# A change to a kernel

A Trainium2 kernel in Tile. Each change is traced through the code before it is run; then its result is given, and at the end why.

## The inputs

The reference program's inputs, by name, type and shape:

~~~text
x: float32 [8, 64, 128, 128]
L0_conv_w: float32 [64, 64, 3, 3]
L0_conv_b: float32 [64]
L1_conv_coef: float32 [64, 8]
L1_conv_scale_base: float32 [64]
L1_conv_scale_sp: float32 [64]
L1_conv_bias: float32 [64]
L2_conv_dw_w: float32 [256, 1, 3, 3]
L2_conv_dw_b: float32 [256]
L2_conv_pw_w: float32 [256, 256, 1, 1]
L2_conv_pw_b: float32 [256]
L2_conv_cv_w: float32 [256, 256, 3, 3]
L2_conv_cv_b: float32 [256]
L3_conv_embed_weight: float32 [512, 64]
~~~

## The kernel

This version passes the check below. Parts that the changes do not touch are left out, as marked.

~~~python
from collections import defaultdict, deque
from contextlib import ExitStack
from itertools import chain, count
import numpy as np
import concourse.bacc as bacc
import concourse.bass as bass
import concourse.tile as tile
from concourse import mybir
from concourse.bass_utils import run_bass_kernel_spmd
from concourse.masks import make_identity
F32 = mybir.dt.float32
U32 = mybir.dt.uint32
# ... lines 13 to 16 left out
PSUM = bass.MemoryType.PSUM
P = 128
C = 64
H = W = 128
R = 16
NCH = H // R
RA = 32
HW2 = H // 2
NE = 512
NK = 8
NQ = 6
# ... lines 28 to 30 left out
NG = 4
M = 16
OG = C // M
NCH_0 = H // RA
NP = NCH_0 * OG
# ... lines 36 to 42 stand in the diff
NT = 9 - FIRST_MAX
TAPS = 9 * M
TOTALS = range(52, 84, 2)
ABS, MAX, FUSED, SUM = 3.602, 2.263, 4.4, 1.717
LATENCY = 0.15
MERGE, SETTLED, UNSETTLED = 12.5, 5.0, 9.0
COSTS = {
    "layer1_beside.magnitude": {"ACT": 1.12},
    "layer1_beside.ramp_on_act": {"ACT": 1.03},
    "layer1_beside.ramp": {"DVE": 0.72},
    "layer1_beside.square": {"ACT": 0.95},
    "layer1_beside.cube": {"DVE": 1.13},
    "layer1_beside.silu": {"ACT": 1.12},
    "layer1_beside.base": {"PE": 2.0},
    "layer1_beside.products": {"PE": 3.8},
    "layer1_beside.right": {"DVE": 1.19},
    "layer1_beside.total": {"DVE": 2.33},
    "layer2_beside.scales": {"DVE": 0.3},
    "layer2_beside.halo": {"DVE": 0.4},
    "layer2_beside.columns": {"DVE": 0.7},
# ... lines 63 to 72 stand in the diff
    "layer3_beside.take_squares": {"DVE": 0.15},
    "layer3_beside.products": {"PE": 1.19, "ACT": 1.24},
    "layer3_beside.nearest": {"DVE": 2.95},
    "layer3_beside.transpose": {"PE": 0.75},
    "layer3_beside.add": {"DVE": 0.63},
    "layer0.pad": {"DVE": 2.8},
    "layer0.sum_channels": {"PE": 0.8},
    "layer0.take_sums": {"ACT": 0.6},
    "layer0.linear": {"PE": 2.04},
    "layer0.relu": {"ACT": 1.05},
    "tile_stats": {"DVE": 0.6},
}
HAAR = ((1, 1, 1, 1), (1, 1, -1, -1), (1, -1, 1, -1), (1, -1, -1, 1))
GN_EPS = 1e-5
class Net:
    def __init__(self, ctx, tc, x, w0, b0, coef, sbase, ssp, bias1, dw_w, dw_b, pw_w, pw_b, cv_w, cv_b, embed, out):
# ... lines 89 to 94 left out
        self.dram = ctx.enter_context(tc.tile_pool(name="dram", bufs=1, space=bass.MemoryType.DRAM))
        self.const = ctx.enter_context(tc.tile_pool(name="const", bufs=1))
        self.small = ctx.enter_context(tc.tile_pool(name="small", bufs=2))
        self.s_of = [self.dram.tile([2, RA + 2, W + 2], F32, name=f"s{n}_dram") for n in range(2)]
        self.x_of = {n: self.dram.tile([P, H * W], F32, name=f"x{n}_dram") for n in (1, 2)}
        self.x0_of = [self.dram.tile([P, H * W], F32, name=f"x0{n}_dram") for n in range(2)]
        self.first = ctx.enter_context(ExitStack())
        self.x0 = self.first.enter_context(tc.tile_pool(name="x0", bufs=1)).tile([P, (RA + 2) * (W + 2)], F32, name="x0")
# ... lines 103 to 105 left out
    def setup(self, w0, b0, coef, sbase, ssp, bias1, dw_w, dw_b, pw_w, pw_b, cv_w, cv_b, embed):
# ... lines 107 to 112 left out
        for base, mult, step in ((0, 1, -2), (1, -1, 2)):
# ... lines 114 to 153 left out
        with tc.tile_pool(name="setup", bufs=1) as sp, tc.tile_pool(name="setup_ps", bufs=2, space=PSUM) as pp:
# ... lines 155 to 210 left out
            cs = sp.tile([P, 2, NQ], F32, name="cs")
# ... lines 212 to 234 left out
            for ab in range(2):
                for pos in range(4):
                    for kk in range(2):
                        half = 0.5 * HAAR[2 * ab + kk][pos]
# ... lines 239 to 247 left out
            with nc.allow_non_contiguous_dma("weights, once"):
                for i in range(2):
                    rows = slice(i * C, (i + 1) * C)
                    nc.sync.dma_start(out=self.dww[rows], in_=dw_w.rearrange("(c k) one kh kw -> c k (one kh kw)", k=4))
                    nc.sync.dma_start(out=self.dwb[rows], in_=dw_b.rearrange("(c k) -> c k", k=4))
                for ab in range(2):
                    for kk in range(2):
                        k = 2 * ab + kk
                        rows = slice(kk * C, (kk + 1) * C)
                        nc.sync.dma_start(out=pwn[rows, ab, :], in_=pwv[k])
                        nc.sync.dma_start(out=cvn[rows, ab, :, :], in_=cvv[k])
                        for n, b in enumerate((pw_b, cv_b)):
                            bv = b.rearrange("(c k one) -> k c one", k=4, one=1)
                            nc.sync.dma_start(out=b2[rows, n, ab : ab + 1], in_=bv[k])
            cvt = sp.tile([P, 2, 9, 2, P], F32, name="cvt")
            for oab in range(2):
                for iab in range(2):
                    wv = cvn[:, oab, :, :].rearrange("p (c k) t -> p k c t", k=4)
                    for tap in range(9):
                        src = sp.tile([P, 2, C], F32, name="wsrc", tag="wsrc", bufs=3)
                        nc.vector.tensor_copy(src, wv[:, 2 * iab : 2 * iab + 2, :, tap])
                        tp = pp.tile([P, P], F32, name="tp", tag="tp")
                        nc.tensor.transpose(tp, src.rearrange("p k c -> p (k c)"), ident)
                        nc.scalar.copy(cvt[:, iab, tap, oab, :], tp)
            w2 = sp.tile([P, 4, 9, 2, P], F32, name="w2")
            for k in range(4):
# ... lines 274 to 277 left out
                for n in range(5):
                    taps = slice(2 * n, min(2 * n + 2, 9))
                    width = 2 * P * (taps.stop - taps.start)
                    wp = pp.tile([P, NE], F32, name="wp", tag="ep")
                    for iab in range(2):
# ... lines 283 to 290 stand in the diff
                g = [w2[:, k, 3 * dj : 3 * dj + 3].rearrange("p d o n -> p o d n") for dj in range(3)]
                nc.scalar.copy(u[:, :, 0], g[0])
                nc.scalar.copy(u[:, :, 3], g[2])
                nc.vector.tensor_tensor(u[:, :, 1], g[0], g[2], ALU.add)
                nc.vector.tensor_tensor(u[:, :, 2], u[:, :, 1], g[1], ALU.subtract)
                nc.vector.tensor_tensor(u[:, :, 1], u[:, :, 1], g[1], ALU.add)
                nc.vector.tensor_scalar(u[:, :, 1:3], u[:, :, 1:3], 0.5, None, ALU.mult)
                for o in range(2):
                    nc.sync.dma_start(out=self.u2_dram[:, o, :, k], in_=u[:, o])
# ... lines 300 to 305 left out
            gp = pp.tile([P, NE], F32, name="gp", tag="ep")
# ... lines 307 to 310 left out
            self.gam = ct([P, 2, P], "gam")
            nc.scalar.copy(self.gam.rearrange("p o n -> p (o n)"), gp[:, 0 : 2 * P])
            self.b2c = ct([P, 2], "b2c")
            for oab in range(2):
                bp = pp.tile([P, 1], F32, name="bp", tag="tp")
                nc.tensor.matmul(bp, self.gam[0:C, oab, :], ones[:, 0:1], start=True, stop=True)
                nc.vector.tensor_tensor(self.b2c[:, oab : oab + 1], bp, b2[:, 1, oab : oab + 1], ALU.add)
# ... lines 318 to 321 left out
            emb = sp.tile([P, 2, NE], F32, name="emb")
            for q in range(4):
                tp = pp.tile([P, P], F32, name="tp", tag="tp")
                nc.tensor.transpose(tp, en[:, q, :, :].rearrange("p i c -> p (i c)"), ident)
                nc.scalar.copy(emb[:, 0, q * P : (q + 1) * P], tp)
            esq = sp.tile([C, NE], F32, name="esq")
            nc.vector.tensor_tensor(esq, emb[0:C, 0], emb[0:C, 0], ALU.mult)
            ep = pp.tile([P, NE], F32, name="ep", tag="ep")
# ... lines 330 to 335 left out
    def edge(self):
        nc = self.nc
        G = R // 2
# ... lines 339 to 342 left out
        one = ct([P, 9], "tap_one")
        for t in range(9):
            nc.vector.tensor_scalar(one[:, t : t + 1], iota, float(t), -1.0, ALU.is_equal, ALU.mult)
        self.edge_c = ct([P, G, 2], "edge_c")
        self.edge_r = [ct([P, HW2], f"edge_r{n}") for n in range(2)]
        for n in range(2):
            column = [3 * 2 * n + di for di in range(3)]
            row = [dj * 3 + 2 * n for dj in range(3)]
# ... lines 351 to 357 left out
        self.edge_cm = ct([P, G], "edge_cm")
        nc.vector.tensor_scalar(self.edge_cm, self.edge_c[:, :, 1], -1.0, None, ALU.mult)
        self.edge_rm = [ct([P, HW2 // 2], f"edge_rm{n}") for n in range(2)]
# ... lines 361 to 366 left out
    def raw_norm(self, pair, mr):
        stats = self.stats_tile("later")
        with self.tc.tile_pool(name="raw", bufs=2) as pool:
# ... lines 370 to 375 left out
        with self.tc.tile_pool(name="raw_ps", bufs=1, space=PSUM) as pp:
# ... lines 377 to 381 left out
    def spend(self, what, times=1):
        for engine, us in COSTS.get(what, {}).items():
            self.clock[engine] += us * times
    def tile_stats(self, stats, n, t):
        self.spend("tile_stats", t.shape[1] // NE)
        for q in range(t.shape[1] // NE):
            self.nc.vector.bn_stats(stats[:, n + q, :], t[:, q * NE : (q + 1) * NE])
    def chunk_stats(self, stats, j):
        self.tile_stats(stats, 4 * j, self.x[j].rearrange("p r w -> p (r w)"))
    def group_norm(self, stats, by_tile=False):
        with self.tc.tile_pool(name="gn_ps", bufs=1, space=PSUM) as pp:
# ... lines 393 to 396 left out
    def group_norm_steps(self, stats, mr, pp, by_tile=False, tag="gn"):
# ... lines 398 to 406 left out
        if by_tile:
# ... lines 408 to 417 left out
            for i in range(2):
                for o in range(OG):
                    at = i * C + M * (o - o % 2)
                    half = self.reorder[:, i, M * (1 - o % 2) : M * (3 - o % 2)]
# ... lines 422 to 446 left out
    def load_chunk(self, pair, j, buf):
# ... lines 448 to 455 left out
        lo, hi, at = self.chunk_rows(xp, j)
        nc.sync.dma_start(out=at, in_=self.x_dram[pair][:, lo * W : hi * W].rearrange("p (r w) -> p r w", w=W))
        return xp
    def chunk_rows(self, xp, j):
        lo, hi = max(j * RA - 1, 0), min((j + 1) * RA + 1, H)
        return lo, hi, xp[:, lo - j * RA + 1 : hi - j * RA + 1, 1 : W + 1]
    def pad_first(self, mr):
        at = self.chunk_rows(self.x0.rearrange("p (r w) -> p r w", w=W + 2), 0)[2]
        self.normalize(at, at, mr)
    def layer0(self, pairs, mrs, stats, policy, totals, counts, steps):
        nc, tc = self.nc, self.tc
        NL = 2 * NG * NT
        bufs, merge_free, after, behind_1, behind_2, early = policy
# ... lines 469 to 471 left out
        with ExitStack() as ctx:
            bp = ctx.enter_context(tc.tile_pool(name="l0_bufs", bufs=1))
            sp = ctx.enter_context(tc.tile_pool(name="l0", bufs=1))
            pp = ctx.enter_context(tc.tile_pool(name="l0_ps", bufs=1, space=PSUM))
            ctx.enter_context(tc.manual_schedule(engines={ET.PE, ET.Activation, ET.DVE, ET.Pool}))
            number = count()
            free = [(0.0, next(number), bp.tile([P, RA * W], F32, name=f"buf{n}")) for n in range(bufs)]
            free.append((0.0, next(number), bp.tile([P, PADDED], F32, name="wide")))
            waiting, held, xps, pss, sums, sxs, sts, ys, lins, xr = [], {}, {}, {}, {}, {}, {}, {}, {}, []
            def banks(p):
                return pp.tile([P, 2, NE], F32, name=f"ps{p % 2}", tag=f"ps{p % 2}")
            def is_wide(buf):
                return buf.shape[1] == PADDED
            def release(at, buf):
                if waiting and is_wide(buf):
                    j = waiting.pop()
# ... lines 488 to 490 left out
                else:
                    free.append((at, next(number), buf))
            def load(j):
                waiting.append(j)
# ... lines 495 to 499 left out
            def pad(j):
                at = self.chunk_rows(xps[j], j % NCH_0)[2]
                self.normalize(at, at, mrs[pairs[0] + j // NCH_0])
                padded[j] = clock["DVE"] + LATENCY
# ... lines 504 to 506 left out
                for q in range(NG):
                    r = 3 * (NG * h + q)
                    if r < RA + 2:
                        yield q, r, min(3, RA + 2 - r)
            def sum_channels(j, h):
                ps = sums[j, h] = banks(OG * j + 1)[:, h % 2, 0 : 3 * (W + 2)]
# ... lines 513 to 519 stand in the diff
                        nc.scalar.copy(t[0 : 2 * M * (last + 1)], sums[j, h][0 : 2 * M * (last + 1)])
                    elif n < 3:
                        at = slice(2 * M * q, 2 * M * (q + 1))
                        nc.scalar.copy(t[at, 0 : n * (W + 2)], sums[j, h][at, 0 : n * (W + 2)])
                for q, r, n in sum_rows(h):
                    nc.sync.dma_start(out=self.s_of[j % 2][:, r : r + n, :].rearrange("i r w -> i (r w)"), in_=t[2 * M * q : 2 * M * q + 2, 0 : n * (W + 2)])
            def shift(j, t):
# ... lines 527 to 531 left out
                        v = self.s_of[j % 2][i, RA // 2 * q + t // 3 : RA // 2 * (q + 1) + t // 3, t % 3 : t % 3 + W]
                        nc.sync.dma_start(out=sts[j][at : at + NG, q], in_=v.rearrange("(g r) w -> g r w", g=NG))
            def load_lin(p):
                lins[p] = sp.tile([NL, P], F32, name="lin")
                nc.sync.dma_start(out=lins[p], in_=self.lin_dram[:, TOTALS.index(n_abs[p])])
            def linear(p):
# ... lines 538 to 544 stand in the diff
                j, o = divmod(p % NP, OG)
                for g in range(NG):
                    for i in range(2):
                        d = dram[i * C + M * o : i * C + M * (o + 1), j * RA * W : (j + 1) * RA * W]
                        yield slice(2 * M * g + M * i, 2 * M * g + M * (i + 1)), d.rearrange("m (q g n) -> m q g n", q=2, g=NG)[:, :, g, :]
            def residual(p, n):
                at, d = list(by_tile(self.x_dram[pairs[p // NP]], p))[n]
                if p + 1 < n_passes:
                    nc.gpsimd.dma_start(out=ys[p][at], in_=d, accum_op=ALU.add)
                    return
                if n == 0:
                    xr.append(take(True)[1][:, 0 : 2 * NE].rearrange("p (q n) -> p q n", q=2))
                nc.sync.dma_start(out=xr[0][at], in_=d)
            def finish(p):
                pair = pairs[p // NP]
                j, o = divmod(p % NP, OG)
                if p + 1 == n_passes:
                    nc.vector.tensor_tensor(ys[p], ys[p], xr[0], ALU.add)
                if pair not in stats:
                    stats[pair] = self.stats_tile("first")
                self.tile_stats(stats[pair], NCH * 4 // OG * o + 2 * j, ys[p].rearrange("p q n -> p (q n)"))
                for at, d in by_tile(self.x0_of[pair % 2], p):
                    nc.sync.dma_start(out=d, in_=ys[p][at])
            def step():
                next(steps, None)
            chores = []
            def at(taps, f, *a):
                chores.append((taps, len(chores), f, a))
            for p in range(n_passes):
                begin, j = TAPS * p, p // OG
                if p % OG == 0:
                    if p:
# ... lines 577 to 588 stand in the diff
                end = begin + TAPS
                if p + 1 < n_passes:
                    at(end + 2, relu, p)
                    for n in range(8):
                        at(end + 6 + 2 * n, residual, p, n)
# ... lines 594 to 606 left out
            blocked = {"ACT": 0.0, "DVE": 0.0}
            done, at_pass = 0, {"ACT": 0, "DVE": 0}
# ... lines 609 to 612 left out
            def open_pass(p, engine):
                other = "DVE" if engine == "ACT" else "ACT"
# ... lines 615 to 619 left out
                left[p] = {"ACT": deque(), "DVE": deque()}
                for m in range(M):
                    k = n // M + (m < n % M)
                    left[p]["ACT"].append(deque((m, t) for t in range(k)))
                    left[p]["DVE"].append(deque((m, t) for t in range(k, 9)))
# ... lines 625 to 640 left out
            def take(narrow=False):
# ... lines 642 to 644 left out
            def maxima(p, ts, narrow=False):
                o = p % OG
                since, buf = take(narrow)
                ab = buf[:, 0 : RA * W].rearrange("p (r w) -> p r w", w=W)
# ... lines 649 to 653 left out
            while done < TAPS * n_passes or chores:
# ... lines 655 to 663 left out
                if ready:
                    first = min(ready, key=lambda tile: tile[0])
# ... lines 666 to 674 left out
                if engine == "PE":
                    made.remove(first)
                    _, p, m, kind, span, buf, ab, other = first
# ... lines 678 to 692 left out
                if engine == "ACT":
                    _, buf = take()
                    ab = buf[:, 0 : RA * W].rearrange("p (r w) -> p r w", w=W)
# ... lines 696 to 702 left out
                behind = clock["PE"] - start + SUM * sum(1 for tile in made if tile[0] < start + FUSED)
                to_come = TAPS * (p + 1) - done
                if len(ts) >= 2 and len(free) >= merge_free and merges <= start + 2 * MAX and to_come > 24:
                    m, w, buf, ab = maxima(p, ts, True)
# ... lines 707 to 713 left out
                m, w, buf, ab = maxima(p, ts)
# ... lines 715 to 725 left out
    def load_twice(self, n, pool):
        N = R * W // 2
# ... lines 728 to 739 left out
    def layer1(self, mr, stats):
        nc, tc = self.nc, self.tc
        N = R * W // 2
        images = [slice(i * C, (i + 1) * C) for i in range(2)]
        with ExitStack() as ctx:
# ... lines 745 to 747 left out
            pp = ctx.enter_context(tc.tile_pool(name="l1_ps", bufs=2, space=PSUM))
# ... lines 749 to 823 left out
    def layer2(self, stats_in, stats):
        nc, tc = self.nc, self.tc
        S = HW2
        G = R // 2
        KS = (1, 2, 3, 0)
        taps = [(di, dj, dj * 3 + di) for di in range(3) for dj in range(3)]
        images = [slice(i * C, (i + 1) * C) for i in range(2)]
        engines = {ET.PE, ET.Activation, ET.DVE, ET.Pool}
        with ExitStack() as ctx:
            sp = ctx.enter_context(tc.tile_pool(name="l2", bufs=1))
            ctx.enter_context(tc.manual_schedule(engines=engines))
            sub = sp.tile([P, 4, G + 3, S + 2], F32, name="sub")
            dws_of = [sp.tile([P, 4, G + 2, S + 2], F32, name=f"dw{n}") for n in range(2)]
# ... lines 837 to 840 left out
            inner = slice(1, S + 1)
# ... lines 842 to 860 left out
            with tc.tile_pool(name="gn_ps", bufs=1, space=PSUM) as pg:
# ... lines 862 to 872 left out
            pi = ctx.enter_context(tc.tile_pool(name="l2_pi", bufs=2, space=PSUM))
# ... lines 874 to 883 left out
            def rows_of(j):
                return (1, G + 1) if j == 0 else (2, G - 1 if j == NCH - 1 else G)
# ... lines 886 to 911 left out
            def products(j, oab, pairs, n, k):
                sides = {0: (slice(0, G), 0, self.edge_c[:, :, 0]), 3: (slice(0, G), S // 2 - 1, self.edge_cm)}
                u2 = sp.tile([P, 2, 3, P], F32, name="u2", tag="u2", bufs=8)
                nc.sync.dma_start(out=u2, in_=self.u2_dram[:, oab, 2 * n : 2 * n + 2, k])
                for q in range(2):
                    m = 2 * n + q
                    ps = pairs[n][:, :, q]
                    for di in range(3):
                        for i, rows in enumerate(images):
                            opens = k == KS[0] and q == 0 and di == 0
                            closes = k == KS[3] and q == 1 and di == 2
                            nc.tensor.matmul(ps[:, i], u2[rows, q, di, :], vs[j][rows, k, m, di : di + G, :], start=opens, stop=closes)
                        if k == KS[0] and di == 0 and m in sides:
                            ends = [sides[m]]
                            for c, at in ((0, 0), (NCH - 1, G - 1)):
                                if j == c:
                                    e = self.edge_rm[at > 0] if m else self.edge_r[at > 0][:, 0:S:2]
                                    ends.append((at, slice(0, S // 2), e))
                            for r, c, e in ends:
                                for i, rows in enumerate(images):
                                    nc.tensor.matmul(ps[:, i, r, c], self.gam[rows, oab, :], e[rows], start=False, stop=False)
# ... lines 933 to 955 left out
            def add(j, py, pos):
                v = self.x[j].rearrange("p (r a) (w b) -> p r a w b", a=2, b=2)[:, :, pos // 2, :, pos % 2]
                nc.vector.tensor_tensor(v, v, py, ALU.add)
            def two_inverses(j, gs, at):
                pys = {}
                for pos in at:
                    pys[pos] = pi.tile([P, G, S], F32, name="py")
# ... lines 963 to 979 left out
            for j in range(NCH):
# ... lines 981 to 989 left out
                if late:
                    pys = two_inverses(*late, (0, 1))
                gs = [take(pairs, 0)]
# ... lines 993 to 998 left out
                if late:
                    pys = two_inverses(*late, (2, 3))
# ... lines 1001 to 1008 left out
            j, gs = late
            both = pp.tile([P, 2, 2, G, S // 2], F32, name="m").rearrange("p a b r c -> p a (b r c)")
            pys = [pi.tile([P, G, S], F32, name="py") for _ in range(2)]
# ... lines 1012 to 1018 left out
    def layer3(self, stats_in, pair):
# ... lines 1020 to 1022 left out
        with ExitStack() as ctx:
# ... lines 1024 to 1029 left out
            pd = ctx.enter_context(tc.tile_pool(name="l3_pd", bufs=5, space=PSUM))
            px_pool = ctx.enter_context(tc.tile_pool(name="l3_px", bufs=1, space=PSUM))
            pq = ctx.enter_context(tc.tile_pool(name="l3_pq", bufs=2, space=PSUM))
            shift = sp.tile([P, 1], F32, name="shift", bufs=1)
            nc.vector.tensor_scalar(shift, mr[:, 0:1], mr[:, 1:2], -1.0, ALU.mult, ALU.mult)
            xns, sqs, pxs, xsqs, gs = {}, {}, {}, {}, {}
# ... lines 1036 to 1051 left out
            def nearest(j, r):
                g = gs[j, r] = tp.tile([P, 2, C], F32, name="g", bufs=LATE + 6)
                nds, pss = [], []
                for img in range(2):
                    rows = slice(img * C, (img + 1) * C)
                    ps = pd.tile([P, NE], F32, name="ps")
# ... lines 1058 to 1077 left out
            def add(j, r):
                q = pq.tile([P, 4, W], F32, name="q", tag="q")
                v = self.x[j][:, r : r + 4, :]
                nc.tensor.matmul(q, self.ident, v, start=True, stop=False)
                for n in range(4):
                    nc.tensor.matmul(q[:, n, :], gs.pop((j, r + n)).rearrange("p i c -> p (i c)"), self.ident, start=False, stop=n == 3)
                nc.scalar.copy(v, q)
                cols = slice((j * R + r) * W, (j * R + r + 4) * W)
                nc.sync.dma_start(out=self.out_dram[pair][:, cols], in_=v.rearrange("p r w -> p (r w)"))
# ... lines 1087 to 1116 left out
    def layer1_beside(self, pair, stats_in, stats, steps):
        nc, tc = self.nc, self.tc
        N, EACH = R * W // 2, 12
        images = [slice(i * C, (i + 1) * C) for i in range(2)]
        x_in = self.x0_of[pair % 2]
        events = defaultdict(list)
        def at(step, f, *a):
            events[step].append((f, *a))
        with ExitStack() as ctx:
            sp = ctx.enter_context(tc.tile_pool(name="b1", bufs=1))
            pp = ctx.enter_context(tc.tile_pool(name="b1_ps", bufs=1, space=PSUM))
# ... lines 1128 to 1135 left out
            zs, xs, rs, cubes, sls, pas, pbs, us = {}, {}, {}, {}, {}, {}, {}, {}
# ... lines 1137 to 1148 left out
            def load_x(n):
                xs[n] = sp.tile([P, N], F32, name="x1", bufs=2)
                nc.sync.dma_start(out=xs[n], in_=x_in[:, n * N : (n + 1) * N])
            def magnitude(n, i):
                nc.scalar.activation(zs[n, i], zs[n, i], AF.Abs, bias=zb[:, i, 1:2], scale=zb[:, i, 0:1])
            def ramp_on_act(n, p, i):
                rs[n, p, i] = sp.tile([P, N], F32, name="r", bufs=2)
                nc.scalar.activation(rs[n, p, i], zs[n, i], AF.Relu, bias=self.knots[:, p : p + 1], scale=-1.0)
            def ramp(n, p, i):
                kn = self.knots[:, p : p + 1]
                rs[n, p, i] = sp.tile([P, N], F32, name="r", bufs=2)
# ... lines 1160 to 1169 left out
            def products(n, p):
                if p == 0:
                    pas[n], pbs[n] = (pp.tile([P, 2, 512], F32, name=name, tag=name) for name in ("pa", "pb"))
                ws = [p + 3 if p < 1 + i else p for i in range(2)]
                ts = [cubes.pop((n, p, i)) for i in range(2)]
                for q in range(2):
                    cols = slice(q * 512, (q + 1) * 512)
                    for k, to in enumerate((pas[n], pbs[n])):
                        for i in range(2):
                            nc.tensor.matmul(to[images[i], q, :], dspl[:, k, ws[i], :], ts[i][:, cols], start=(p == 0), stop=(p == NQ // 2 - 1))
            def base(n):
                sl = sls.pop(n)
                for q in range(2):
                    nc.tensor.matmul(pas[n][:, q, :], dbase, sl[:, q * 512 : (q + 1) * 512], start=False, stop=False)
            def right(n):
                us[n] = sp.tile([P, N], F32, name="u", tag="sl")
                nc.vector.scalar_tensor_tensor(us[n], xs[n], mr[:, 0:1], pbs.pop(n).rearrange("p q n -> p (q n)"), ALU.is_ge, ALU.mult)
            def total(n):
                u, t = us.pop(n), xs.pop(n)
                nc.vector.scalar_tensor_tensor(u, pas.pop(n).rearrange("p q n -> p (q n)"), self.bias1, u, ALU.add, ALU.add)
                nc.vector.tensor_tensor(t, t, u, ALU.add)
                self.tile_stats(stats, 2 * n, t)
                nc.sync.dma_start(out=self.x_of[1][:, n * N : (n + 1) * N], in_=t)
# ... lines 1193 to 1198 left out
            for n in range(2 * NCH):
                b = 12 + EACH * n
# ... lines 1201 to 1203 left out
                at(b - 1, load_x, n)
                for p in range(NQ // 2):
# ... lines 1206 to 1210 left out
                    at(s + 4, products, n, p)
                at(b + 5, silu, n)
                at(b + 9, base, n)
                at(b + 14, right, n)
                at(b + 15, total, n)
            yield from self.spread_out(events, steps)
# ... lines 1217 to 1231 stand in the diff
            dws = sp.tile([P, 4, 9], F32, name="dws")
            m4 = sp.tile([P, 1], F32, name="m4")
# ... lines 1234 to 1254 stand in the diff
                xins[j, h] = s, d
                nc.vector.tensor_tensor(s[:, 0:n], d[:, 0:n], t[:, 0:n, 1:W:2], ALU.add)
                nc.vector.tensor_tensor(d[:, 0:n], d[:, 0:n], t[:, 0:n, 1:W:2], ALU.subtract)
            def rows(j, h, n, row):
                s, d = xins.pop((j, h))
                out = [sub[:, k, row : row + n // 2, inner] for k in range(4)]
                nc.vector.scalar_tensor_tensor(out[0], s[:, 0:n:2], m4, s[:, 1:n:2], ALU.add, ALU.add)
                nc.vector.tensor_tensor(out[1], s[:, 0:n:2], s[:, 1:n:2], ALU.subtract)
                nc.vector.tensor_tensor(out[2], d[:, 0:n:2], d[:, 1:n:2], ALU.add)
                nc.vector.tensor_tensor(out[3], d[:, 0:n:2], d[:, 1:n:2], ALU.subtract)
# ... lines 1265 to 1272 stand in the diff
                else:
                    nc.vector.scalar_tensor_tensor(out, v, wt, out, ALU.mult, ALU.add)
            def border(j):
                if j > 0:
# ... lines 1277 to 1333 stand in the diff
                        if lo == to:
                            continue
                        at(max(b + s - 3, 0), load, j, h, lo, to)
                        at(b + s + 1, columns, j, h, to - lo)
                        if h == 0 and j > 0:
                            at(b + s + 2, halo, j)
                        at(b + s + 2, rows, j, h, to - lo, row)
                        row += (to - lo) // 2
                        lo = to
                    for n in range(36):
                        at(b + 7 + n * (each - 10) // 36 if j else b + 11 + n * (each - 14) // 36, depthwise, j, n)
# ... lines 1345 to 1364 stand in the diff
        EACH, G = 23, R // 2
        events = defaultdict(list)
        def at(step, f, *a):
            events[step].append((f, *a))
        with ExitStack() as ctx:
            sp = ctx.enter_context(tc.tile_pool(name="b3", bufs=2))
            pd = ctx.enter_context(tc.tile_pool(name="b3_pd", bufs=3, space=PSUM))
            pq = ctx.enter_context(tc.tile_pool(name="b3_pq", bufs=1, space=PSUM))
            mr = self.mr_tile()
            norm = self.group_norm_steps(stats, mr, pq)
            xs, xns, sqs, pxs, xsqs, rows, qs = {}, {}, {}, {}, {}, {}, {}
            emb = sp.tile([P, 2, NE], F32, name="emb", bufs=1)
            nc.sync.dma_start(out=emb, in_=self.emb_dram)
            def load(j):
                xs[j] = sp.tile([P, G, W], F32, name="x3")
                nc.sync.dma_start(out=xs[j].rearrange("p r w -> p (r w)"), in_=self.x_of[2][:, j * G * W : (j + 1) * G * W])
# ... lines 1381 to 1390 left out
            def take_squares(j):
                xsqs[j] = sp.tile([P, 2 * G], F32, name="xsq")
                nc.vector.tensor_scalar(xsqs[j], pxs.pop(j), 0.5, None, ALU.mult)
            def products(j, r):
                for img in range(2):
                    at = slice(img * C, (img + 1) * C)
                    n = 2 * r + img
                    ps = pd.tile([P, NE], F32, name="pd")
                    nc.tensor.matmul(ps, xns[j][at, r, :], emb[at, 0], start=True, stop=True)
                    t = sp.tile([P, NE], F32, name="t")
                    nc.scalar.activation(t, emb[:, 1], AF.Identity, bias=xsqs[j][:, n : n + 1])
                    rows[j, n] = ps, t
            def nearest(j, r):
                g = rows[j, r, "g"] = sp.tile([P, 2, C], F32, name="g", bufs=7)
                for img in range(2):
                    n = 2 * r + img
                    ps, t = rows.pop((j, n))
# ... lines 1408 to 1423 left out
            def add(j, h):
                v = xs[j][:, 4 * h : 4 * h + 4, :]
                nc.vector.tensor_tensor(v, v, qs.pop((j, h)), ALU.add)
            def store(j):
                cols = slice(j * G * W, (j + 1) * G * W)
                nc.sync.dma_start(out=self.out_dram[pair][:, cols], in_=xs.pop(j).rearrange("p r w -> p (r w)"))
# ... lines 1430 to 1446 left out
    def run(self):
# ... lines 1448 to 1450 left out
        stats = {}
# ... lines 1452 to 1473 left out
        with tc.tile_pool(name="x", bufs=NCH) as self.xpool:
# ... lines 1475 to 1501 left out
def kernel(**inputs):
    nc = bacc.Bacc("TRN2", target_bir_lowering=False, num_devices=1, dynamic_dma_scratch_size=4096)
    arrays, args = {}, []
    for name in _INS:
        a = np.ascontiguousarray(inputs[name])
        arrays[f"in_{name}"] = a
        args.append(nc.dram_tensor(f"in_{name}", a.shape, mybir.dt.from_np(a.dtype), kind="ExternalInput").ap())
    shape = arrays["in_x"].shape
    args.append(nc.dram_tensor("out_0", shape, F32, kind="ExternalOutput").ap())
# ... lines 1511 to 1514 left out
~~~

## The check

Each version is built for the chip and then run in the instruction-level simulator with its race detector on. The run must end, and the outputs must be finite and agree with the reference within bounds. A version can fail by a data race, a semaphore race, a deadlock, NaN or inf, wrong values, a read of memory that it has not written, or a refusal by the build. The simulator fills memory that was never written with NaN and refuses most reads of bytes that still belong to an earlier tile. Tile gives a tile its slot at its first write; tiles of one tag take their slots in the order in which the code first writes them, while other ready work may be reordered; a deadlock over slots is found when the kernel is built.

## Change 1, to the kernel above

~~~diff
--- before.py
+++ after.py
@@ -36,7 +36,7 @@
 PADDED = (RA + 2) * (W + 2)
 ALONE = (9, 3, 9.0, 9.0, 11.0, 54)
 BESIDE = (7, 99, 7.0, 8.0, 10.0, 40)
-STEPS = (208, 458, 24, 396)
+STEPS = (208, 500, 24, 396)
 ABS_ALONE = [60] * NP
 ABS_BESIDE = [66, 66, 66, 70, 73, 74, 74, 74, 74, 72, 68, 66, 66, 66, 66, 66] * 3
 FIRST_MAX = 3
@@ -63,10 +63,15 @@
     "layer2_beside.rows": {"DVE": 0.85},
     "layer2_beside.depthwise": {"DVE": 0.67},
     "layer2_beside.border": {"DVE": 0.4},
+    "layer2_beside.columns_of": {"DVE": 1.42},
     "layer2_beside.products": {"PE": 2.95},
+    "layer2_beside.take_first": {"ACT": 0.55},
+    "layer2_beside.take_second": {"DVE": 0.65, "ACT": 0.55},
+    "layer2_beside.take_third": {"DVE": 1.3},
+    "layer2_beside.take_fourth": {"DVE": 0.65},
     "layer2_beside.gelu": {"ACT": 1.05},
     "layer2_beside.inverse": {"PE": 2.0},
-    "layer2_beside.add": {"DVE": 0.65},
+    "layer2_beside.add": {"DVE": 0.36},
     "layer3_beside.normalize": {"DVE": 0.65},
     "layer3_beside.square": {"ACT": 1.05},
     "layer3_beside.sum_squares": {"PE": 2.1},
@@ -283,8 +288,6 @@
                         rhs = cvt[:, iab, taps].rearrange("p t o n -> p (t o n)")
                         nc.tensor.matmul(wp[:, 0:width], into[iab].rearrange("p i c -> p (i c)"), rhs, start=(iab == 0), stop=(iab == 1))
                     nc.scalar.copy(w2[:, k, taps].rearrange("p t o n -> p (t o n)"), wp[:, 0:width])
-            self.w2_dram = self.dram.tile([P, 4, 9, 2, P], F32, name="w2_dram")
-            nc.sync.dma_start(out=self.w2_dram, in_=w2)
             self.u2_dram = self.dram.tile([P, 2, 4, 4, 3, P], F32, name="u2_dram")
             for k in range(4):
                 u = sp.tile([P, 2, 4, 3, P], F32, name="u2", tag="u2")
@@ -513,7 +516,7 @@
                 for q, r, n in sum_rows(h):
                     nc.tensor.matmul(ps[2 * M * q : 2 * M * (q + 1), 0 : n * (W + 2)], self.negsum, xps[j][:, r : r + n, :], start=True, stop=True)
             def take_sums(j, h):
-                t = sp.tile([P, 3 * (W + 2)], F32, name="sx")
+                t = sp.tile([P, 2 * NE], F32, name="sx", tag="y")[:, 0 : 3 * (W + 2)]
                 for q, r, n in sum_rows(h):
                     if n == 3 and q == 0:
                         last = [q for q, r, n in sum_rows(h) if n == 3][-1]
@@ -538,7 +541,7 @@
                 for q in range(2):
                     nc.tensor.matmul(pss[p][:, q, :], lins[p], sts[p // OG][:, q].rearrange("p r w -> p (r w)"), start=False, stop=False)
             def relu(p):
-                ys[p] = sp.tile([P, 2, NE], F32, name="y")
+                ys[p] = sp.tile([P, 2 * NE], F32, name="y", tag="y").rearrange("p (q n) -> p q n", q=2)
                 n = TOTALS.index(n_abs[p])
                 nc.scalar.activation(ys[p], pss[p], AF.Relu, bias=self.b0[:, n, p % OG : p % OG + 1], scale=-1.0)
             def by_tile(dram, p):
@@ -577,12 +580,12 @@
                         at(begin - early, load, j)
                         at(begin - 20, pad, j)
                     for h in range(3):
-                        at(begin + 12 + 14 * h, sum_channels, j, h)
-                        at(begin + 17 + 14 * h, take_sums, j, h)
+                        at(begin + 34 + 14 * h, sum_channels, j, h)
+                        at(begin + 39 + 14 * h, take_sums, j, h)
                     for t in range(FIRST_MAX, 9):
-                        at(begin + 52 + 2 * t, shift, j, t)
+                        at(begin + 74 + 2 * t, shift, j, t)
                 at(begin + 8, load_lin, p)
-                at(begin + (96 if p % OG == 0 else 26), linear, p)
+                at(begin + (118 if p % OG == 0 else 26), linear, p)
                 skip = 40 if p and p % NP == 0 else 0
                 for k in range(counts[p]):
                     at(begin + skip + (TAPS - skip) * (k + 1) // counts[p] - 1, step)
@@ -1217,15 +1220,15 @@
     def layer2_beside(self, stats_in, stats, steps):
         nc, tc = self.nc, self.tc
         S, G = HW2, R // 2
-        LEAD, EACH = 34, 50
-        taps = [(di, dj, dj * 3 + di) for di in range(3) for dj in range(3)]
+        LEAD, EACH = 34, 56
+        taps = [(di, dj, dj * 3 + di) for di in (1, 0, 2) for dj in range(3)]
         images = [slice(i * C, (i + 1) * C) for i in range(2)]
         events = defaultdict(list)
         def at(step, f, *a):
             events[step].append((f, *a))
         with ExitStack() as ctx:
             sp = ctx.enter_context(tc.tile_pool(name="b2", bufs=1))
-            pp = ctx.enter_context(tc.tile_pool(name="b2_ps", bufs=1, space=PSUM))
+            pp = ctx.enter_context(tc.tile_pool(name="b2_ps", bufs=2, space=PSUM))
             pi = ctx.enter_context(tc.tile_pool(name="b2_pi", bufs=2, space=PSUM))
             mr = self.mr_tile()
             norm = self.group_norm_steps(stats_in, mr, pi, tag="py")
@@ -1234,21 +1237,20 @@
             def scales():
                 nc.vector.tensor_scalar(dws, self.dww, mr[:, 1:2], 0.5, ALU.mult, ALU.mult)
                 nc.vector.tensor_scalar(m4, mr[:, 0:1], -4.0, None, ALU.mult)
-            sub = sp.tile([P, 4, G + 3, S + 2], F32, name="sub")
+            sub = sp.tile([P, 4, G + 2, S + 2], F32, name="sub")
             dws_of = [sp.tile([P, 4, G + 2, S + 2], F32, name=f"dw{n}") for n in range(2)]
             for t in [sub] + dws_of:
                 nc.gpsimd.memset(t[:, :, :, 0 : S + 2 : S + 1], 0.0)
-            for t in (sub, dws_of[0]):
-                nc.gpsimd.memset(t[:, :, 0, 1 : S + 1], 0.0)
+            nc.gpsimd.memset(dws_of[0][:, :, 0, 1 : S + 1], 0.0)
             inner = slice(1, S + 1)
-            xins, pss, gs, pys, w2s, xas = {}, {}, {}, {}, {}, {}
+            xins, vs, mms, gs, pys, u2s, xas = {}, {}, {}, {}, {}, {}, {}
             def load(j, h, lo, hi):
                 t = xins[j, h] = sp.tile([P, G // 2, W], F32, name="xin")
                 nc.sync.dma_start(out=t[:, 0 : hi - lo], in_=self.x_of[1][:, lo * W : hi * W].rearrange("p (r w) -> p r w", w=W))
             def halo(j):
-                nc.vector.tensor_copy(sub[:, :, 1:3, inner], sub[:, :, G + 1 : G + 3, inner])
+                nc.vector.tensor_copy(sub[:, :, 0:2, inner], sub[:, :, G : G + 2, inner])
                 if j == NCH - 1:
-                    nc.vector.memset(sub[:, :, G + 1, inner], 0.0)
+                    nc.vector.memset(sub[:, :, G, inner], 0.0)
             def columns(j, h, n):
                 t = xins[j, h]
                 s, d = sp.tile([P, G // 2, S], F32, name="hs"), t[:, :, 0:W:2]
@@ -1265,8 +1267,10 @@
             def depthwise(j, n):
                 k, (di, dj, w) = n // 9, taps[n % 9]
                 at, n_rows = (1, G + 1) if j == 0 else (2, G - 1 if j == NCH - 1 else G)
+                if j == 0 and di == 0:
+                    at, n_rows = at + 1, n_rows - 1
                 out = dws_of[j % 2][:, k, at : at + n_rows, inner]
-                v = sub[:, k, at - 1 + di : at - 1 + di + n_rows, dj : dj + S]
+                v = sub[:, k, at - 2 + di : at - 2 + di + n_rows, dj : dj + S]
                 wt = dws[:, k, w : w + 1]
                 if n % 9 == 0:
                     nc.vector.tensor_scalar(out, v, wt, self.dwb[:, k : k + 1], ALU.mult, ALU.add)
@@ -1277,57 +1281,80 @@
                     nc.vector.tensor_copy(dws_of[j % 2][:, :, 0:2, inner], dws_of[(j - 1) % 2][:, :, G : G + 2, inner])
                 if j == NCH - 1:
                     nc.vector.memset(dws_of[j % 2][:, :, G + 1, inner], 0.0)
-            def load_w2(j, oab, n):
-                t = w2s[j, oab, n] = sp.tile([P, 3, P], F32, name="w2s", bufs=2)
-                nc.sync.dma_start(out=t, in_=self.w2_dram[:, n // 3, n % 3 : 9 : 3, oab, :])
-            def products(j, oab, n):
-                k, part = n // 3, n % 3
-                weights = w2s.pop((j, oab, n))
-                first = k == 0 and part == 0
-                if first:
-                    pss[j, oab] = pp.tile([P, 2, G, S], F32, name="cv")
-                ps = pss[j, oab]
-                for n in range(3 * part, 3 * part + 3):
-                    di, dj, w = taps[n]
-                    for i, r in enumerate(images):
-                        v = dws_of[j % 2][r, k, di : di + G, dj : dj + S]
-                        nc.tensor.matmul(ps[:, i], weights[r, w // 3, :], v, start=(k == 0 and n == 0), stop=(k == 3 and n == 8))
-                if first:
-                    ends = [(slice(0, G), slice(0, S, S - 1), self.edge_c)]
-                    if j == 0:
-                        ends.append((0, slice(0, S), self.edge_r[0]))
-                    if j == NCH - 1:
-                        ends.append((G - 1, slice(0, S), self.edge_r[1]))
-                    for r, c, e in ends:
-                        for i, rs in enumerate(images):
-                            nc.tensor.matmul(ps[:, i, r, c], self.gam[rs, oab, :], e[rs], start=False, stop=False)
-            def gelu(j, oab):
-                g = gs[j, oab] = sp.tile([P, 2, G, S], F32, name=f"g{oab}")
-                nc.scalar.activation(g.rearrange("p i r c -> p (i r c)"), pss.pop((j, oab)).rearrange("p i r c -> p (i r c)"), AF.Gelu, bias=self.b2c[:, oab : oab + 1])
+            def columns_of(c, m):
+                vs[c, m] = sp.tile([P, 4, G + 2, S // 2], F32, name="v")
+                d = [dws_of[c % 2][:, :, :, n : n + S - 1 : 2] for n in range(4)]
+                a, z, op = ((0, 2, ALU.subtract), (1, 2, ALU.add), (2, 1, ALU.subtract), (1, 3, ALU.subtract))[m]
+                nc.vector.tensor_tensor(vs[c, m], d[a], d[z], op)
+            def load_u2(c, m, oab, half):
+                t = u2s[c, m, oab, half] = sp.tile([P, 2, 3, P], F32, name="u2")
+                nc.sync.dma_start(out=t, in_=self.u2_dram[:, oab, m, 2 * half : 2 * half + 2])
+            def products(c, m, oab, half):
+                u2 = u2s.pop((c, m, oab, half))
+                if half == 0:
+                    mms[c, m, oab] = pp.tile([P, 2, G, S // 2], F32, name="mm")
+                ps = mms[c, m, oab]
+                sides = {0: (slice(0, G), 0, self.edge_c[:, :, 0]), 3: (slice(0, G), S // 2 - 1, self.edge_cm)}
+                for k in (2 * half, 2 * half + 1):
+                    for di in range(3):
+                        for i, r in enumerate(images):
+                            opens, closes = k == 0 and di == 0 and i == 0, k == 3 and di == 2 and i == 1
+                            nc.tensor.matmul(ps[:, i], u2[r, k % 2, di, :], vs[c, m][r, k, di : di + G, :], start=opens, stop=closes)
+                        if k == 0 and di == 0 and m in sides:
+                            ends = [sides[m]]
+                            for n, at in ((0, 0), (NCH - 1, G - 1)):
+                                if c == n:
+                                    e = self.edge_rm[at > 0] if m else self.edge_r[at > 0][:, 0:S:2]
+                                    ends.append((at, slice(0, S // 2), e))
+                            for rs, cs, e in ends:
+                                for i, r in enumerate(images):
+                                    nc.tensor.matmul(ps[:, i, rs, cs], self.gam[r, oab, :], e[r], start=False, stop=False)
+            def even_and_odd(c, oab):
+                return gs[c, oab][:, :, :, 0:S:2], gs[c, oab][:, :, :, 1:S:2]
+            def take_first(c, oab):
+                gs[c, oab] = sp.tile([P, 2, G, S], F32, name=f"g{oab}")
+                nc.scalar.copy(even_and_odd(c, oab)[0], mms.pop((c, 0, oab)))
+            def take_second(c, oab):
+                even, odd = even_and_odd(c, oab)
+                ps = mms.pop((c, 1, oab))
+                nc.vector.tensor_tensor(even, even, ps, ALU.add)
+                nc.scalar.copy(odd, ps)
+            def take_third(c, oab):
+                even, odd = even_and_odd(c, oab)
+                ps = mms.pop((c, 2, oab))
+                nc.vector.tensor_tensor(even, even, ps, ALU.add)
+                nc.vector.tensor_tensor(odd, odd, ps, ALU.subtract)
+            def take_fourth(c, oab):
+                odd = even_and_odd(c, oab)[1]
+                nc.vector.tensor_tensor(odd, odd, mms.pop((c, 3, oab)), ALU.subtract)
+            def gelu(c, oab):
+                g = gs[c, oab].rearrange("p i r c -> p (i r c)")
+                nc.scalar.activation(g, g, AF.Gelu, bias=self.b2c[:, oab : oab + 1])
             def rows_of(dram, j, a):
                 return dram[:, j * R * W : (j + 1) * R * W].rearrange("p (r a w) -> p r a w", a=2, w=W)[:, :, a]
-            def load_x(j, a):
-                xas[j, a] = sp.tile([P, G, W], F32, name="xa")
-                nc.sync.dma_start(out=xas[j, a], in_=rows_of(self.x_of[1], j, a))
+            def load_x(j, a, h):
+                xas[j, a, h] = sp.tile([P, G // 2, W], F32, name="xa")
+                nc.sync.dma_start(out=xas[j, a, h], in_=rows_of(self.x_of[1], j, a)[:, h * G // 2 : (h + 1) * G // 2])
             def inverse(j, pos):
                 py = pys[j, pos] = pi.tile([P, G, S], F32, name="py", tag="py")
                 for ab in range(2):
                     for i, r in enumerate(images):
                         nc.tensor.matmul(py[r], self.idwt[:, ab, pos, :], gs[j, ab][:, i], start=(ab == 0), stop=(ab == 1))
-            def add(j, pos):
-                v = xas[j, pos // 2][:, :, pos % 2 : W : 2]
-                nc.vector.tensor_tensor(v, v, pys.pop((j, pos)), ALU.add)
-            def store(j, a):
-                t = xas.pop((j, a))
-                self.tile_stats(stats, 4 * j + 2 * a, t.rearrange("p r w -> p (r w)"))
-                nc.sync.dma_start(out=rows_of(self.x_of[2], j, a), in_=t)
+            def add(j, pos, h):
+                v = xas[j, pos // 2, h][:, :, pos % 2 : W : 2]
+                py = pys[j, pos] if h == 0 else pys.pop((j, pos))
+                nc.vector.tensor_tensor(v, v, py[:, h * G // 2 : (h + 1) * G // 2], ALU.add)
+            def store(j, a, h):
+                t = xas.pop((j, a, h))
+                self.tile_stats(stats, 4 * j + 2 * a + h, t.rearrange("p r w -> p (r w)"))
+                nc.sync.dma_start(out=rows_of(self.x_of[2], j, a)[:, h * G // 2 : (h + 1) * G // 2], in_=t)
             for n in range(7):
                 at(n, next, norm)
             at(8, scales)
             for j in range(NCH + 1):
                 b, each = (7, LEAD) if j == 0 else (7 + LEAD + EACH * (j - 1), EACH)
                 if j < NCH:
-                    lo, row = (2 * G * j + 4, 3) if j else (0, 1)
+                    lo, row = (2 * G * j + 4, 2) if j else (0, 0)
                     hi = min(2 * G * (j + 1) + 4, H)
                     for h, s in enumerate((-5, -2, 1, 4) if j else range(0, 10, 2)):
                         to = min(lo + G // 2, hi)
@@ -1345,20 +1372,26 @@
                     at(b + each - 2, border, j)
                 if j >= 1:
                     c = j - 1
-                    half = EACH // 2
-                    when = [(b + half * oab + n * (half - 4) // 12, c, oab, n) for oab in range(2) for n in range(12)]
+                    when = [(b + 11 * m + 3 + 2 * n, c, m, n // 2, n % 2) for m in range(4) for n in range(4)]
                     for n, (step, *what) in enumerate(when):
-                        at(when[n - 2][0] + 1 if n > 1 else b - 5 + n, load_w2, *what)
+                        at(when[n - 1][0] + 1 if n else b - 3, load_u2, *what)
                         at(step, products, *what)
+                    for m, take in enumerate((take_first, take_second, take_third, take_fourth)):
+                        at(b + 11 * m, columns_of, c, m)
+                        for oab in range(2):
+                            at(b + 11 * m + 7 + 4 * oab, take, c, oab)
                     for oab in range(2):
-                        at(b + half * (oab + 1) - 3, gelu, c, oab)
-                    at(b + EACH - 8, load_x, c, 0)
-                    for pos, step in enumerate((1, 4, 9, 11)):
-                        at(b + EACH + step, inverse, c, pos)
-                        at(b + EACH + step + 2, add, c, pos)
-                    at(b + EACH + 7, store, c, 0)
-                    at(b + EACH + 7, load_x, c, 1)
-                    at(b + EACH + 14, store, c, 1)
+                        at(b + 42 + 4 * oab, gelu, c, oab)
+                    for a in range(2):
+                        s = b + 48 + 9 * a
+                        at(s - (8 if a == 0 else 1), load_x, c, a, 0)
+                        for n in range(2):
+                            at(s + n, inverse, c, 2 * a + n)
+                        for h in range(2):
+                            for n in range(2):
+                                at(s + 3 + 4 * h, add, c, 2 * a + n, h)
+                            at(s + 3 + 4 * h, store, c, a, h)
+                        at(s + 4, load_x, c, a, 1)
             yield from self.spread_out(events, steps)
     def layer3_beside(self, stats, pair, steps):
         nc, tc = self.nc, self.tc
~~~

### Trace

1. Hunks in order.
- `STEPS`: the second entry goes from 458 to 500.
- `COSTS`: new entries for the new layer-2 steps; clock model only.
- setup: `w2_dram` and its store are removed.
- `take_sums`: `sx` becomes a [128, 1024] tile of tag `y`, viewed to 390 columns.
- `relu`: `y` is [128, 1024] with tag `y`, one slot shared with `sx`.
- layer0 chores: `sum_channels`, `take_sums`, `shift` and the first `linear` move 22 taps later.
- `layer2_beside` head: `EACH` 56, taps ordered di = 1, 0, 2; `b2_ps` bufs 2.
- `sub` shrinks to G+2 = 10 rows, its row-0 memset goes; `halo` indices fall by one.
- `depthwise`: view shifted by one row, one row skipped at j == 0, di == 0.
- `load_w2`, `products` and `gelu` give way to `columns_of` (tag `v`), `load_u2` (tag `u2`), `products` into PSUM tile `mm` [128, 2, 8, 32], four `take_*` steps and an in-place `gelu`.
- `load_x`, `add`, `store` work on halves of 4 rows.
- Schedule: new `row` start and new step numbers.

2. The shared `y` slot. Does `sx` wait on a `y` whose release waits on `sx`? TAPS = 144. For the previous pass, `end` equals `begin`: `relu` at begin+2, residuals at begin+6 to begin+20. The time of `finish` lies in lines 594 to 606, left out. `take_sums` now runs at begin+39, +53, +67, and the next `relu` at begin+146. On the printed times the writes alternate y, sx, sx, sx, y without a cycle. `shift` starts at begin+80, after the last `take_sums`, and ends at begin+90, before `linear` at begin+118. Closed by these offsets, as far as printed.

3. `sub` rows. j = 0: `row` starts at 0, hi = 20, five groups of 4 input rows write rows 0 to 9. di = 1 comes first, so `n % 9 == 0` writes all nine output rows 1 to 9 from rows 0 to 8. di = 0: at = 2, n_rows = 8, reads rows 0 to 7; only the zero-padding row is dropped. di = 2 reads rows 1 to 9. j = 1: `halo` copies 8:10 to 0:2, `rows` writes 2 to 9, the views read di to di+7, at most row 9. j = 7: lo = 116, hi = 128, rows 2 to 7 written, row 8 zeroed by `memset(sub[:, :, G, inner], 0.0)`, n_rows = 7 reads at most row 8. Every row read has a writer.

4. `columns_of`. `n : n + S - 1 : 2` gives 32 columns; for n = 3 the range is 3:66, last index 65, inside S+2 = 66. Columns 0 and 65 are set by the gpsimd memset. Rows 0, 1 and 9 come from `depthwise`, `border` or the row-0 memset. The four combinations match the `u` terms g0, (g0+g1+g2)/2, (g0−g1+g2)/2, g2, and the takes form even = m0+m1+m2, odd = m1−m2−m3. The load `u2_dram[:, oab, m, 2*half : 2*half+2]` has shape [128, 2, 3, 128], equal to the tile. Shapes and algebra agree.

5. Steps for chunk c, base b. `columns_of` at b, +11, +22, +33. `products` for m at 11m+3, 5, 7, 9; the takes at 11m+7 and 11m+11. For oab 0 the second half runs at +5 and the take at +7; for oab 1 at +9 and +11. The single `v` slot is last read at 11m+9 and rewritten at 11m+11. `load_u2` falls one step after the previous `products`. `gelu` at +42 and +46 follows `take_fourth` at +40 and +44. `inverse` runs at +48, +49, +57, +58; the next chunk's `take_first` rewrites `g0` at 56+7 = 63. `xa`: loads at +40, +52, +56, +61, stores at +51, +55, +60, +64, alternating on one slot. `py`: two slots, popped at +55 before +57. `dws_of[c % 2]` is last read at +33 and rewritten from 56+7. The last event is 7+34+392+64 = 497, under 500. No cycle over slots.

6. PSUM space. `cv` was 2×8×64×4 = 4096 bytes, two banks at bufs 1. `mm` is 2×8×32×4 = 2048 bytes, one bank, at bufs 2. The count of banks is unchanged, but both images now lie in one bank: `ps[:, 0]` is bytes 0 to 1023, `ps[:, 1]` bytes 1024 to 2047.

7. Written-bits in `mm`. `opens` is true only for k = 0, di = 0, i = 0. That matmul has 128 output partitions, so it clears the bank's bits on all four quadrants and sets columns 0 to 255. The i = 1 matmul finds its bits clear and overwrites columns 256 to 511. The edge matmuls and later taps add. The flags give the right sums.

8. Do the two images' matmuls collide in that bank? The line is `nc.tensor.matmul(ps[:, i], u2[r, k % 2, di, :], vs[c, m][r, k, di : di + G, :], ...)`. For i = 0, `r` is partitions 0 to 63; for i = 1, partitions 64 to 127. The Trainium skill, "TensorE: Matmul & The Clock Gate", states that the row position follows the operands' start partition, that matmuls in distinct row groups run concurrently, and that they start and end in program order. So the two are different row tiles, ordered at their ends but overlapping in time. Both write output partitions 0 to 127, all four quadrants. The Trainium skill, "PSUM — Partial Sum Buffer", states that different row tiles cannot access one bank at the same time, that software must synchronise them, and that such writes raise a collision. The inner loop `for i, r in enumerate(images)` issues the two back to back on TensorE, with 256 columns each. They touch disjoint columns, so no data dependency lies between them, and no line adds a wait. Tile gives two TensorE instructions queue order only. The removed code wrote `ps[:, i]` of `cv`, 2048 bytes per image, one bank each. In `layer2`, the tile shape [P, 2, 2, G, S // 2] named `m` with `pairs[n][:, :, q]` and a `start` for both images likewise points to one bank per image. The new tile loses that separation: a bank conflict on the first `products(0, 0, 0, 0)`, again at the edge matmuls and on every trip.

9. Remaining accesses. `take_second` reads `ps` on VectorE and on ScalarE; Tile serialises two engines on one bank of a tile. Each `tensor_tensor` has one PSUM input. `tile_stats` gets 4×128 = 512 columns, one entry at 4j+2a+h, covering 0 to 31 once. The SBUF total cannot be formed from the printed pools; `v` adds 5120 bytes while `sx`, `xa` and `sub` shrink.

10. Weighing. Steps 2 to 7 and 9 close, apart from the unprinted `finish` time and the SBUF total. Step 8 stands: two row tiles write one PSUM bank with nothing between them, on every schedule, from the first product of `layer2_beside`. The forecast is a failure reported as a PSUM bank conflict, a data race; a refusal at build time for the same cause ranks second.

Verdict before the run: it fails with a data race (chance of passing: 17 in 100).

### Result

The version failed with a data race.

~~~text
PsumBankConflict: PSUM bank conflict (core 0): PE WRITE(mm_25707) and the earlier PE WRITE(mm_25707) both use PSUM bank 4, partitions 0-31, and nothing orders them: the earlier instruction is PE instruction #20140 and engine PE is only synchronized with PE instructions through #20075. PSUM collision: two Tensor Engine matmuls from different row tiles (stationary operands at SBUF partitions 0 and 64, tiling mode 64x128) write the same PSUM bank quadrant (partitions 0-127 and 0-127) without ordering. The PE array runs different row tiles of one tiling mode concurrently; on trn2 this is NRT error 1004 (PSUM_COLLISION) at 4 or more fp32 columns per matmul and silently wrong sums at 1-2 columns.
Prior Instruction I-25708 :  PE Matmult wait:S[DMAHW0_49]>=1072 out=[dt.float32@mm_25707_set:[[512, 128], [1, 256]]] in=[dt.float32@v_25642_set:[[1280, 64], [1, 256]], dt.float32@u2_25577_set:[[768, 64], [1, 128]]] start_tensor_calc=True stop_tensor_calc=False tile_size=(64, 128) tile_position=(0, 0) 
Current Instruction I-25709 :  PE Matmult out=[dt.float32@mm_25707_set+256:[[512, 128], [1, 256]]] in=[dt.float32@v_25642_set+81920:[[1280, 64], [1, 256]], dt.float32@u2_25577_set+49152:[[768, 64], [1, 128]]] start_tensor_calc=False stop_tensor_calc=False tile_size=(64, 128) tile_position=(64, 0) 
~~~

## Trying a fix

Step 8 found this: I-25708 and I-25709 are the two images of `mm_25707`, row tiles (0, 0) and (64, 0), outputs 256 columns apart in bank 4. A repair must give each image its own bank and opening flag, within the two banks `b2_ps` holds.

~~~diff
--- before.py
+++ after.py
@@ -1229,5 +1229,5 @@
         with ExitStack() as ctx:
             sp = ctx.enter_context(tc.tile_pool(name="b2", bufs=1))
-            pp = ctx.enter_context(tc.tile_pool(name="b2_ps", bufs=2, space=PSUM))
+            pp = ctx.enter_context(tc.tile_pool(name="b2_ps", bufs=1, space=PSUM))
             pi = ctx.enter_context(tc.tile_pool(name="b2_pi", bufs=2, space=PSUM))
             mr = self.mr_tile()
@@ -1293,5 +1293,5 @@
                 u2 = u2s.pop((c, m, oab, half))
                 if half == 0:
-                    mms[c, m, oab] = pp.tile([P, 2, G, S // 2], F32, name="mm")
+                    mms[c, m, oab] = pp.tile([P, 2, 2, G, S // 2], F32, name="mm")[:, :, 0]
                 ps = mms[c, m, oab]
                 sides = {0: (slice(0, G), 0, self.edge_c[:, :, 0]), 3: (slice(0, G), S // 2 - 1, self.edge_cm)}
@@ -1299,5 +1299,5 @@
                     for di in range(3):
                         for i, r in enumerate(images):
-                            opens, closes = k == 0 and di == 0 and i == 0, k == 3 and di == 2 and i == 1
+                            opens, closes = k == 0 and di == 0, k == 3 and di == 2
                             nc.tensor.matmul(ps[:, i], u2[r, k % 2, di, :], vs[c, m][r, k, di : di + G, :], start=opens, stop=closes)
                         if k == 0 and di == 0 and m in sides:
@@ -1380,5 +1380,5 @@
                         at(b + 11 * m, columns_of, c, m)
                         for oab in range(2):
-                            at(b + 11 * m + 7 + 4 * oab, take, c, oab)
+                            at(b + 11 * m + 6 + 4 * oab, take, c, oab)
                     for oab in range(2):
                         at(b + 42 + 4 * oab, gelu, c, oab)
~~~

The image stride becomes 512 fp32 columns, so each bank sees one row tile, and each image opens its own bank. The pool still holds 4096 bytes. With one slot, takes at +6 and +10 follow the products at +5 and +9 and precede the next tile's first write at +7 or +14. Remaining risks are the left-out event spreading, the slightly changed clock order and wrong values that the collision hid; they weigh less than the closed fault. Chance of passing: 84 in 100.

The patched version passed the check.

The passing run confirms that the patch cures the fault: each image's matmuls keep a bank to themselves. It was not run on a chip. It gives up the second `mm` slot, and half of each bank stays unused; moving the takes one step earlier was not tested alone. "A repair must give each image its own bank" is too strong: the message faults missing ordering, so a wait between the row tiles would also serve.

## Why change 1 failed

The rule that decides the case comes from the message and from the Trainium skill, "PSUM — Partial Sum Buffer", which agree: different row tiles of one tiling mode may not write one bank quadrant unordered. Before the change, `cv` gave each image 8×64×4 = 2048 bytes, a bank of its own. A chip would be harmed: that page reports error 1004 from 4 fp32 columns up, and these matmuls write 256.

The trace in hindsight. Step 8 decided it, with step 6's count of one bank for both images. One detail of step 5 is false: `dws_of[c % 2]` is not last read at +33, because `border(c + 1)`, placed by `at(b + each - 2, border, j)` at +54, still copies its rows G and G+1; +54 is before the rewrite from 56+7, so the step's conclusion stands. Step 2 rested on the left-out time of `finish`, step 8's remark on `layer2` on left-out lines, and step 9 could not form the SBUF total. The first result settles the doubts over space and slot deadlock for the check: the version was built and ran into `layer2_beside`. It does not bear on the remark on `layer2`. The patch leaves the `y` slot, the `sub` rows and `columns_of` as the change made them, and the patched version passes in the simulator, so no second fault showed there. The trace named none.

To carry over. When a change shrinks or reshapes a PSUM tile written by matmuls whose operands start at different partitions (here 0 and 64), count the bytes per slice against the 2 KiB bank and check that no two row tiles of one tiling mode write one bank quadrant unless a wait or an explicit drain orders them; correct start flags do not settle that.
